# A change to a kernel

A Trainium2 kernel in raw Bass. Each change is traced through the code before it is run; then its result is given, and at the end why.

## The kernel

This version passes the check below. Parts that the changes do not touch are left out, as marked.

~~~python
from contextlib import ExitStack
import numpy as np
import concourse.bass as bass
from concourse import mybir
F32 = mybir.dt.float32
F32R = mybir.dt.float32r
BF16 = mybir.dt.bfloat16
I32 = mybir.dt.int32
ALU = mybir.AluOpType
ACT = mybir.ActivationFunctionType
X = mybir.AxisListType.X
P = 128
B, S, D = 8, 512, 128
NT = S // P
NH, HD = 16, 8
NG = NH // 4
NE, NS = 8, 64
N = NE * NS
# ... lines 19 to 22 left out
TS = 64
# ... lines 24 to 26 left out
QUARTER = NC // 4
# ... lines 28 to 38 left out
CREDIT = 1
# ... lines 40 to 43 left out
        self.engine = dict(uses)
# ... lines 45 to 50 left out
    def bank(self, use):
        return self.banks[self.order.index(use) % len(self.banks)]
# ... lines 53 to 56 left out
    def wait_free(self, pe, use, i):
        k = self.order.index(use) - len(self.banks)
        if k >= 0:
            before = self.order[k]
            pe.wait_ge(self.taken[self.engine[before]], CREDIT + self.emptied(before, i))
        else:
            for e, n in self.total.items():
                if n:
                    pe.wait_ge(self.taken[e], CREDIT + i * n)
# ... lines 66 to 70 left out
    def bank(self, use):
        return self.place[use]
    def wait_free(self, pe, use, now, before):
        k = [u for _, u in self.seq].index(use)
        for part, index in ((self.seq[:k], now), (self.seq, before)):
            for h, u in reversed(part):
                if h in index and self.place[u] == self.place[use]:
                    pe.wait_ge(h.taken[h.engine[u]], CREDIT + h.emptied(u, index[h]))
                    return
class Order:
    def __init__(self, eng, done, per, i, first):
        self.eng, self.sem, self.base, self.n, self.first, self.per = eng, done, i * per, 0, first, per
# ... lines 83 to 97 left out
def build(nc, A, out, taps=None):
    ctx = ExitStack()
    with ctx:
        def sb(name, shape, dt=F32):
            return ctx.enter_context(nc.sbuf_tensor(name, shape, dt))
        def sem(name):
            return ctx.enter_context(nc.semaphore(name))
        ps = ctx.enter_context(nc.psum_tensor("ps", [P, 8, 512], F32))
# ... lines 106 to 118 left out
        bias_o = sb("bias_o", [P, D])
        qk_gb = sb("qk_gb", [P, 4])
        slot_T = sb("slot_T", [P, N])
        gamma_x = sb("gamma_x", [P, 1])
        gamma_s = sb("gamma_s", [P, 1])
        e_w = sb("e_w", [P, HID + HC * D])
        e_w1 = e_w[:, 0:HID]
        e_w2 = e_w[:, HID:HID + HC * D].rearrange("p (c d) -> p c d", c=HC)
        w_mix = sb("w_mix", [P, QW])
        w_o1 = sb("w_o1", [P, D])
        ln12 = sb("ln12", [P, 2])
        late = sb("late", [P, 14 * HID])
# ... lines 131 to 136 stand in the diff
        kr = sb("kr", [P, NG, S], F32R)
        hilo = sb("hilo", [P, 2, 2, S], F32R)
# ... lines 139 to 171 left out
        p_mix_late = cm.take(3 * HD, TS)
# ... lines 173 to 191 left out
        c1 = Carve()
# ... lines 193 to 201 left out
        v_aug = c1.take(NT, NH, 32)
# ... lines 203 to 224 left out
        slots = c1.take(N)
# ... lines 226 to 228 left out
        heads_sq = qk_sq.rearrange("p t (w d) -> p (t w) d", d=HD)
# ... lines 230 to 232 left out
        x1T = c1.take(S)
        x2T = c1.take(S)
# ... lines 235 to 240 left out
        c0 = Carve(moe_at)
# ... lines 242 to 249 left out
        c2 = Carve()
# ... lines 251 to 257 left out
        c2.at = prob_at
# ... lines 259 to 277 left out
        h1 = c2.take(4, D)
        y3 = c2.take(4, D)
        y4 = c2.take(4, D)
        x3 = [c2.take(4, D) for _ in range(2)]
        x3_T = c2.take(S)
        x4 = c2.take(4, D)
        gate = c2.take(2, S)
        up = c2.take(2, S)
        w_s = [c2.take(QUARTER * HD, CH, HD + 1) for _ in range(2)]
        k_u = [c2.take(QUARTER * HD, HD, CH + 1) for _ in range(2)]
        live = [tile[:, :, :, CH].rearrange("p (c v) d -> p c v d", v=HD) for tile in k_u]
        v_neg = [tile[:, :, :, HD].rearrange("p (c v) j -> p c v j", v=HD) for tile in w_s]
        st_both = slot_T[:, 256:256 + 64].rearrange("p (k a b) -> p k a b", k=2, a=8)
# ... lines 291 to 296 stand in the diff
        w_loaded = sem("w_loaded")
        consts = sem("consts")
# ... lines 299 to 306 left out
        f_ready, f_act, f_dve = sem("f_ready"), sem("f_act"), sem("f_dve")
# ... lines 308 to 314 left out
        rep_loaded = [sem("rep_loaded_low"), sem("rep_loaded_high")]
# ... lines 316 to 324 left out
        last_loaded, last_added = sem("last_loaded"), sem("last_added")
# ... lines 326 to 328 left out
        norms_done, x2_added = sem("norms_done"), sem("x2_added")
# ... lines 330 to 343 left out
        l_squared, l_kb = sem("l_squared"), sem("l_kb")
# ... lines 345 to 347 left out
        setup_pool = sem("setup_pool")
        counted = [g_ready, g_act, tail_done, scan_done, w_placed, v_negated, f_ready, f_act, f_dve, pv_ready, pv_act, v_placed, front_done, x_loaded, x_biased, t_ready, t_act, t_dve, n_ready, n_act, n_dve, moe_done, rec_done, qk_squared, qk_normed, split_done, *split_stored, *rep_loaded, *max_placed, k_ready, k_dve, s_ready, s_taken, p_ready, p_taken, p_causal, x1_ready, xr_ready, top_ready, inv_ready, x2_ready, proj_stored, x2_stored, m_ready, m_act, m_dve, pairs_made, l_squared, l_kb, norms_done, x2_added, h_done, a1_ready, a1_act, a1_dve, a2_ready, a2_act, a2_dve, gated1, gated2, qk_made, qkd_done, om_made, om_summed, ln3_done, ln4_done, hn_done, x3_ready, x4_ready, stored, dve_done, *sc_loaded, pre_loaded, pre_stored, wy_done, *x2_loaded, h_added, h_squared, o_stored, o_loaded, hist_kept, x1_done]
        F = Handoff(f_ready, {"act": f_act, "dve": f_dve}, [],
# ... lines 351 to 354 left out
        N1 = Handoff(n_ready, {"act": n_act, "dve": n_dve}, [],
                     [(f"pv{g}", "dve") for g in range(NG)] + [("aT", "act"), ("ao", "dve"), ("x1T", "act")])
        T = Handoff(t_ready, {"act": t_act, "dve": t_dve}, [],
# ... lines 358 to 361 left out
        TL = Handoff(m_ready, {"act": m_act, "dve": m_dve}, [],
# ... lines 363 to 365 left out
        G = Handoff(g_ready, {"act": g_act}, [], [("x2T", "act")] + [(f"c{t}", "act") for t in range(NT)])
# ... lines 367 to 389 left out
        PU = len(p_units) // NG
        XL = Handoff(s_ready, {"dve": s_taken}, [], [(f"x{k}", "dve") for k in range(NX)])
        XE = Handoff(s_ready, {"dve": s_taken}, [], [(f"e{k}", "dve") for k in range(NX)])
# ... lines 393 to 400 left out
        turns = [u for _, u in seq if u not in beside]
        pairs = Ring(None, seq, {**{u: 2 * (k % 2) for k, u in enumerate(turns)}, **{u: 6 for u in beside}})
        assert len(turns) % 2 == 0
        shared = [(F, "xT", 7), (T, "L0", 5), (T, "L1", 7), (T, "L2", 4), (F, "qkv0", 5), (XE, beside[0], 7), (F, "qkv1", 4),
                  (F, "qkv2", 5), (XE, beside[1], 7), (F, "qkv3", 4), (T, "L3", 5), (XE, beside[2], 7), (T, "M0", 4),
# ... lines 406 to 421 stand in the diff
            if R is N1 and use == "x1T" and isinstance(b, int) and b == B - 1:
                return border_x1T
            if R is G and isinstance(b, int) and b >= B - 2:
                return border_proj[b][use]
            return ring.bank(use) if use in ring.place else R.bank(use)
        def moe_of(b):
            return (TL, 0) if isinstance(b, int) and b == B - 1 else (T, b)
# ... lines 429 to 457 left out
        def _(sp):
            def load(dst, src, loaded=w_loaded, **kw):
                sp.dma_start(dst, src, **kw).then_inc(loaded, 16)
            def load_x(b, first=False):
                if not first:
                    sp.wait_ge(x_biased, CREDIT + b)
                    sp.wait_ge(f_ready, CREDIT + F.filled("xT", b - 1))
# ... lines 465 to 490 left out
            sp.wait_ge(setup_pool, 4)
# ... lines 492 to 494 left out
            def replicate(b):
                def store_part(j, c, part):
                    sp.dma_start((q_rep, k_rep)[j][:, c, :, :], hilo[:, j, part, :].bitcast(F32)).then_inc(split_stored[j], 16)
                sp.wait_ge(f_dve, CREDIT + F.emptied("qT", b))
                store_part(0, 0, 0)
                store_part(0, 1, 0)
                sp.wait_ge(f_dve, CREDIT + F.emptied("kT", b))
# ... lines 502 to 507 left out
            def load_half(b, half):
                if b > 0:
                    sp.wait_ge(p_ready, CREDIT + (b - 1) * len(p_units) + (half + 1) * (len(p_units) // 2))
                for j, dst in enumerate((qr, kr)):
                    sp.wait_ge(split_stored[j], CREDIT + (b + 1) * 48)
                    gs = slice(2 * half, 2 * half + 2)
                    sp.dma_start(dst[:, gs, :].bitcast(F32),
                                 (q_rep, k_rep)[j].rearrange("(g h) c d t -> (h c d) g t", g=NG)[:, gs, :]) \
                        .then_inc(rep_loaded[half], 16)
            def place_maxima(b, h):
                sp.wait_ge((f_dve, k_dve)[h], CREDIT + (F.emptied("nm0", b), K.emptied("nm1", b))[h])
# ... lines 519 to 521 left out
            def store(b):
                sp.wait_ge(g_act, CREDIT + (b + 1) * len(G.order))
# ... lines 524 to 552 left out
            def turn(b, kept, tail, x):
# ... lines 554 to 559 left out
                if tail is not None:
                    store(tail)
                    store_x2(tail)
# ... lines 563 to 565 left out
                if tail is not None:
                    load_heads(tail)
            sp.wait_ge(f_dve, CREDIT + F.emptied("qT", 0))
            for c, part in ((0, 0), (1, 0)):
                sp.dma_start(q_rep[:, c, :, :], hilo[:, 0, part, :].bitcast(F32)).then_inc(split_stored[0], 16)
            sp.wait_ge(split_done, CREDIT + 1)
# ... lines 572 to 577 stand in the diff
            load_x(1)
            place_maxima(0, 0)
            turn(0, None, None, 2)
# ... lines 581 to 674 left out
        def _(g):
            g.memset(ident[:, :], 0.0).then_inc(setup_pool, 1)
            g.memset(mask_qk[:, :], 0.0).then_inc(setup_pool, 1)
            g.memset(ones_zeros[:, 0, :], 0.0).then_inc(setup_pool, 1)
            g.memset(ones_zeros[:, 1, :], 1.0).then_inc(setup_pool, 1)
            g.wait_ge(setup_pool, 4)
            g.affine_select(out=ident[:, :], in_=ident[:, :], compare_op=ALU.not_equal, fill=1.0,
                            base=0, pattern=[[-1, P]], channel_multiplier=1).then_inc(setup_pool, 1)
            g.affine_select(out=mask_qk[:, :], in_=mask_qk[:, :], compare_op=ALU.is_ge, fill=MASK,
# ... lines 684 to 692 stand in the diff
                g.tensor_tensor(qk_sq, qk, qk, ALU.mult).then_inc(qk_squared, 1)
            def low_part(b, j):
                g.wait_ge(f_dve, CREDIT + F.emptied(("qT", "kT")[j], b))
                g.tensor_tensor(hilo[:, j, 1, :], qk_T[:, j, :], hilo[:, j, 0, :].bitcast(F32), ALU.subtract) \
                    .then_inc(split_done, 1)
            def place_v(b):
                g.wait_ge(pv_ready, CREDIT + b * len(V.order))
                g.tensor_tensor(v_aug[:, :, :, 0:HD], v_new.rearrange("p t (h d) -> p t h d", d=HD),
                                v_aug[:, :, :, HD:HD + 1].broadcast_to([P, NT, NH, HD]), ALU.mult).then_inc(v_placed, 1)
            def add_bias(b, first=False):
                g.wait_ge(x_loaded, CREDIT + (b + 1) * 16)
                if not first:
                    g.wait_ge(n_dve, CREDIT + N1.emptied("ao", b - 1))
                g.tensor_tensor(xbo, xb, bias_o[:, :].unsqueeze(1).broadcast_to([P, NT, D]), ALU.add) \
                    .then_inc(x_biased, 1)
            def causal(b, gg, jt):
                g.wait_ge(p_taken, CREDIT + b * len(p_units) + gg * PU + 2 * jt + 2)
                g.sem_inc(p_arrived, 1)
# ... lines 711 to 713 left out
            def squares_heads(b, front):
                mix, _ = mix_of(b)
                if beside_last(b):
                    g.wait_ge(last_loaded, 32)
                else:
                    g.wait_ge(pre_loaded, CREDIT + (b + 1) * 32)
                if front is not None:
                    g.wait_ge(f_ready, CREDIT + F.filled("kT", front))
                qk_p = mix[:, 0:2 * HD, :].rearrange("p (w d) t -> p w t d", w=2)
                g.tensor_tensor(heads_sq.rearrange("p (w t) d -> p w t d", w=2), qk_p, qk_p, ALU.mult).then_inc(l_squared, 1)
            def scale_heads(b):
                p = heads
                r_q, r_k = p.r[:, 0:TS], p.r[:, TS:2 * TS]
                g.wait_ge(norms_done, CREDIT + (b + 1) * DVE_NORMS)
# ... lines 728 to 736 left out
                g.tensor_tensor(p.kd, p_mix[:, HD:2 * HD, :], r_k.unsqueeze(1).broadcast_to([P, HD, TS]), ALU.mult).then_inc(l_kb, 1)
# ... lines 738 to 745 left out
            def add_combined(b):
                g.wait_ge(t_act, CREDIT + T.emptied("mo", b))
# ... lines 748 to 774 left out
            def last_slot():
                for gg in range(NG):
                    for jt in range(NT):
                        causal(B - 1, gg, jt)
# ... lines 779 to 791 stand in the diff
            slot(0, None, 1, None)
            slot(1, 0, 2, None)
# ... lines 794 to 797 left out
            def out_products(t, h, q, x3_first):
                cs = slice(q * QUARTER, (q + 1) * QUARTER)
                half, hs = q // 2, slice(q % 2 * QUARTER, (q % 2 + 1) * QUARTER)
# ... lines 801 to 822 left out
            def normalise_h(t, h):
                g.wait_ge(h_done, CREDIT + (t + 1) * DVE_H)
                g.tensor_tensor(hn, h1, st_h[:, 3, :].unsqueeze(2).broadcast_to([P, 4, D]), ALU.mult).then_inc(hn_done, 1)
                g.tensor_tensor(x2t[h], x2t[h], h1, ALU.add).then_inc(x2_added, 1)
# ... lines 827 to 856 left out
        def _(pe):
# ... lines 858 to 872 left out
            def fill(use, turn):
                ring.wait_free(pe, use, *turn)
# ... lines 875 to 883 left out
            def project_qkv(b, turn, t):
                pe.wait_ge(f_act, CREDIT + F.emptied("xT", b))
# ... lines 886 to 891 left out
            def scores_for_maxima(b, use, turn):
                k = int(use[1:])
                if k in (0, NX // 2):
                    pe.wait_ge(rep_loaded[k * 2 // NX], CREDIT + (b + 1) * 32)
                it, pr, gs = x_units[k]
                pairs.wait_free(pe, use, *turn)
                at = pairs.bank(use)
                if use in beside:
                    ring.wait_free(pe, use, *turn)
# ... lines 901 to 910 left out
                for bank in banks:
                    last = pe.matmul(bank[:, :, it * P:w], ident_b[:, :],
                                     mask_qk[:, :].unsqueeze(1).broadcast_to([P, len(gs), P]), start=False, stop=True)
                last.then_inc(s_ready, 1)
            def idle_matmuls(n, bank=6):
                for _ in range(n):
                    pe.matmul(ps[:, bank, :], ident_b[:, :], mask_qk[:, :].unsqueeze(1).broadcast_to([P, 4, P]),
                              start=True, stop=True)
            def transpose_maxima(b, turn, h):
                pe.wait_ge(s_taken, CREDIT + b * NX + (h + 1) * (NX // 2))
                transposes(f"nm{h}", turn, [neg_max[:, 8 * h:8 * h + 8, :].rearrange("p h t -> p (h t)")]) \
# ... lines 922 to 927 stand in the diff
                        q = 2 * pr + n
                        rows = slice(32 * q, 32 * q + 32)
                        last = pe.matmul(ps[:, pairs.bank(f"s{k}") + n, 0:S - jt * P], kr[rows, gg, jt * P:(jt + 1) * P],
                                         qr[rows, gg, jt * P:S], start=True, stop=True)
                    last.then_inc(p_ready, 1)
            def products(b, gg, jt):
# ... lines 934 to 937 left out
                pe.wait_ge(p_causal, CREDIT + b * NG * NT + gg * NT + jt + 1)
                bank = ps[:, V.bank(f"pvT{gg}"), :]
# ... lines 940 to 948 left out
            def transpose_att(b, turn):
                pe.wait_ge(n_dve, CREDIT + N1.emptied(f"pv{NG - 1}", b))
                transposes("aT", turn, [att[:, t, :] for t in range(NT)]).then_inc(n_ready, 1)
            def project_att(b, turn):
                pe.wait_ge(n_act, CREDIT + N1.emptied("aT", b))
# ... lines 954 to 958 left out
            def transpose_x1(b, turn):
                pe.wait_ge(xr_ready, CREDIT + b + 1)
                transposes("x1T", turn, [xr[:, t, :] for t in range(NT)]).then_inc(n_ready, 1)
            def token_logits(b, turn, t):
                if t == 0:
                    pe.wait_ge(n_act, CREDIT + N1.emptied("x1T", b))
# ... lines 965 to 969 left out
            def transpose_combine(b, turn, t):
                pe.wait_ge(t_act, CREDIT + T.emptied(f"L{t}", b))
                transposes(f"cT{t}", turn, [comb[:, t, c * P:(c + 1) * P] for c in range(4)]).then_inc(t_ready, 1)
            def transpose_dispatch(b, turn, c):
                pe.wait_ge(t_act, CREDIT + T.emptied(f"M{c}", b))
                transposes(f"dT{c}", turn, [disp_T[:, c, t * P:(t + 1) * P] for t in range(NT)]).then_inc(t_ready, 1)
            def gather_slots(b, turn):
                pe.wait_ge(t_dve, CREDIT + T.emptied("dT3", b))
# ... lines 978 to 983 left out
            def transpose_slots(b, turn):
                pe.wait_ge(t_act, CREDIT + T.emptied("sn", b))
                transposes("slots", turn, [slots_n[:, c, :] for c in range(4)]).then_inc(t_ready, 1)
            def expert_hidden(b, turn, c):
                pe.wait_ge(t_act, CREDIT + T.emptied("slots", b))
                pe.matmul(fill(f"h{c}", turn), e_w1[:, c * P:(c + 1) * P], slots, start=True, stop=True) \
                    .then_inc(t_ready, 1)
            def expert_out(b, turn, ns):
                pe.wait_ge(t_act, CREDIT + T.emptied(f"h{HC - 1}", b))
# ... lines 993 to 999 left out
            def combine(b, turn, ts):
                pe.wait_ge(t_act, CREDIT + T.emptied("pr", b))
# ... lines 1002 to 1008 left out
            def transpose_x2(b, turn):
                pe.wait_ge(x2_ready, CREDIT + b + 1)
                transposes("x2T", turn, [y_sq[:, t, :] for t in range(NT)]).then_inc(g_ready, 1)
            def project(b, turn, j):
                pe.wait_ge(g_act, CREDIT + G.emptied("x2T", b))
# ... lines 1014 to 1016 left out
            def slot(b, moe, front, tail, before, last=False):
# ... lines 1018 to 1021 left out
                def early():
                    nonlocal early_at
                    if b is not None:
                        if early_at == X_LATE:
                            idle_matmuls(1)
# ... lines 1027 to 1031 left out
                    token_logits(moe, turn, 0)
                    token_logits(moe, turn, 1)
                early()
# ... lines 1035 to 1041 stand in the diff
                        if b is not None and gg < NG:
# ... lines 1043 to 1059 stand in the diff
                            if (gg, jt) in ((0, 0), (0, 1)):
                                project_qkv(front, turn, 2 * jt + 1)
                            if (gg, jt) == Q_TURNED:
# ... lines 1063 to 1099 left out
                        if b is not None and (gg, jt) == (4, 1):
                            turn_products(b, turn, 2)
                        if b is not None and gg >= 1:
# ... lines 1103 to 1123 stand in the diff
                        idle_matmuls(40)
                    transpose_x2(tail, turn)
                if chain_only:
                    idle_matmuls(4, 0)
                if b is not None:
                    project_att(b, turn)
                if chain_only:
                    idle_matmuls(2, 0)
# ... lines 1132 to 1146 left out
                for end, piece in zip(UNITS_TO, pieces):
# ... lines 1148 to 1150 left out
                    if end == X_AT and b is not None:
                        if front is not None and not filled:
                            idle_matmuls(2)
# ... lines 1154 to 1156 left out
                    elif filled and front is not None:
                        idle_matmuls(2)
                maxima_to(X_LATE)
                if front is not None and not filled:
                    idle_matmuls(4)
# ... lines 1162 to 1175 stand in the diff
            idle_matmuls(30, 3)
            pe.wait_ge(split_stored[1], CREDIT + 48)
            idle_matmuls(12, 3)
            for k in range(X_LATE):
                idle_matmuls(2, 4)
                scores_for_maxima(0, f"x{k}", first)
                if k == 3:
                    pe.wait_ge(w_final, 1)
                    turn_weights(6, [raw_slot[:, j, :] for j in range(4)]).then_inc(slot_turned, 1)
                if k == NM_AT:
# ... lines 1186 to 1191 left out
            with pe.Fori(0, B - 4) as i:
                slot(i + 3, i + 2, i + 4, i + 1, {N1: i + 2, K: i + 2, XE: i + 2, AS: i + 2, T: i + 1, F: i + 3, XL: i + 3, G: i})
            turn = slot(B - 1, B - 2, None, B - 3,
                        {N1: B - 2, K: B - 2, XE: B - 2, AS: B - 2, T: B - 3, F: B - 1, XL: B - 1, G: B - 4}, True)
# ... lines 1196 to 1203 left out
            def late_slot_logits(c):
                pe.matmul(late_bank(f"M{c}"), slot_T[:, c * P:(c + 1) * P], x1T, start=True, stop=True).then_inc(m_ready, 1)
            def late_token_logits(t):
                pe.matmul(late_bank(f"L{t}"), x1T[:, t * P:(t + 1) * P], slot_T[:, :], start=True, stop=True).then_inc(m_ready, 1)
# ... lines 1208 to 1210 left out
            def late_hidden(c):
                pe.matmul(late_bank(f"h{c}"), e_w1[:, c * P:(c + 1) * P], slots, start=True, stop=True).then_inc(m_ready, 1)
# ... lines 1213 to 1284 left out
            taken(TL, "cT0")
            late_project(B - 2, 3)
            taken(TL, "cT1")
            for n in range(4):
                for c in range(HC):
                    r = pe.matmul(late_bank("pr")[:, n * P:(n + 1) * P], h_T_late[:, c, n * P:(n + 1) * P], e_w2[:, c, :],
                                  start=(c == 0), stop=(c == HC - 1))
            r.then_inc(m_ready, 1)
            taken(TL, "cT3")
            taken(TL, "pr")
            for t in range(NT):
                for n in range(4):
# ... lines 1297 to 1303 stand in the diff
                taken(G, ("x2T", "c0", "c1", "c2")[j], B - 2)
                late_project(B - 1, j)
            pe.wait_ge(t_act, CREDIT + (B - 1) * T.total["act"])
            pe.wait_ge(t_dve, CREDIT + (B - 1) * T.total["dve"])
            pe.wait_ge(m_act, CREDIT + TL.total["act"])
            pe.wait_ge(m_dve, CREDIT + TL.total["dve"])
            pe.wait_ge(n_act, CREDIT + B * N1.total["act"])
            pe.wait_ge(n_dve, CREDIT + B * N1.total["dve"])
            pe.wait_ge(g_act, CREDIT + B * len(G.order))
            def transposes2(use, turn, srcs):
                ring2.wait_free(pe, use, *turn)
                bank = ps[:, ring2.bank(use), :]
# ... lines 1316 to 1417 left out
        def _(act):
# ... lines 1419 to 1429 left out
            def take_xT(b):
                act.wait_ge(qk_normed, CREDIT + b)
                take(F, "xT", b, xT, lambda p: p).then_inc(f_act, 1)
            def take_qkv(b, t):
# ... lines 1434 to 1437 left out
                act.activation(v_new[:, t, :], ps[:, ring.bank(f"qkv{t}"), 2 * D:3 * D], ACT.Copy).then_inc(f_act, 1)
            def exponential(b, gg, jt, pr):
# ... lines 1440 to 1448 left out
                act.activation(prob[:, gg % 2, 2 * pr:2 * pr + 2, p_off[jt]:p_off[jt] + w],
                               ps[:, bank:bank + 2, 0:w], ACT.Exp).then_inc(p_taken, 1)
            def take_products(b, gg):
                if gg >= 2:
                    act.wait_ge(n_ready, CREDIT + N1.filled(f"pv{gg - 2}", b))
                else:
                    act.wait_ge(n_ready, CREDIT + b * len(N1.order))
                take(V, f"pvT{gg}", b, pv_T[:, gg % 2, :], lambda p: p).then_inc(pv_act, 1)
            def take_logits(b, n, t):
                j, dst = {"L": (0, comb), "M": (1, disp_T)}[n]
                R, _ = moe_of(b)
                act.wait_ge(top_ready, CREDIT + b * 8 + 4 * (j if R is T else 1 - j) + t + 1)
                take(R, f"{n}{t}", b, dst[:, t, :], lambda p: p, ACT.Exp, bias=neg_top[:, j, t:t + 1],
                     accum_out=z_sum[:, j, t:t + 1]).then_inc(R.taken["act"], 1)
            def take_combine(b, t):
                R, _ = moe_of(b)
                take(R, f"cT{t}", b, comb_T[:, :, t * P:(t + 1) * P],
                     lambda p: p.rearrange("p (c s) -> p c s", c=4)).then_inc(R.taken["act"], 1)
            def take_gathered(b):
                R, _ = moe_of(b)
# ... lines 1469 to 1473 left out
            def take_slots(b):
                R, _ = moe_of(b)
                take(R, "slots", b, slots, lambda p: p, ACT.Identity, scale=gamma_x[:, 0:1]).then_inc(R.taken["act"], 1)
            def take_hidden(b, c):
                R, _ = moe_of(b)
                take(R, f"h{c}", b, (h_T if R is T else h_T_late)[:, c, :], lambda p: p, ACT.Gelu).then_inc(R.taken["act"], 1)
            def take_expert_out(b):
                R, _ = moe_of(b)
                take(R, "pr", b, done_e, lambda p: p.rearrange("p (c s) -> p c s", c=4)).then_inc(R.taken["act"], 1)
# ... lines 1483 to 1489 left out
            def take_att(b):
                take(N1, "aT", b, act_T, lambda p: p).then_inc(n_act, 1)
            def take_x2(b):
                take(G, "x2T", b, x2T, lambda p: p).then_inc(g_act, 1)
            def take_projections(b):
                act.wait_ge(proj_stored, CREDIT + b * 32)
                for j in range(3):
                    take(G, f"c{j}", b, proj[:, j, :], lambda p: p, ACT.Silu).then_inc(g_act, 1)
                take(G, "c3", b, beta_s, lambda p: p[0:NH, :], ACT.Tanh, scale=0.5).then_inc(g_act, 1)
            def take_x1(b):
                take(N1, "x1T", b, x1T, lambda p: p).then_inc(n_act, 1)
# ... lines 1501 to 1564 left out
            act.wait_ge(setup_pool, 7)
# ... lines 1566 to 1570 left out
            act.wait_ge(f_dve, CREDIT + F.emptied("kT", 0))
            for c, part in ((0, 0), (2, 0)):
                act.dma_start(k_rep[:, c, :, :], hilo[:, 1, part, :].bitcast(F32)).then_inc(split_stored[1], 16)
            act.wait_ge(split_done, CREDIT + 2)
# ... lines 1575 to 1580 stand in the diff
            act.wait_ge(setup_pool, 8)
            slot(0, None, 1, None)
            slot(1, 0, 2, None)
# ... lines 1584 to 1591 left out
            def make_x2(b):
                act.wait_ge(bias_made, b - B + 4)
                act.wait_ge(x2_stored, CREDIT + b * 16)
                normed(x2, y_moe, st_e).then_inc(x2_made, 1)
            def square_heads(b):
                act.wait_ge(norms_done, CREDIT + b * DVE_NORMS)
                mix, _ = mix_of(b)
                act.activation(heads_sq.rearrange("p (w t) d -> p w t d", w=2),
                               mix[:, 0:2 * HD, :].rearrange("p (w d) t -> p w t d", w=2), ACT.Square).then_inc(l_squared, 1)
# ... lines 1601 to 1623 left out
            make_x2(B - 2)
            take_expert_out(B - 1)
            act.wait_ge(pre_loaded, CREDIT + (B - 2) * 32)
            square_heads(B - 2)
# ... lines 1628 to 1635 stand in the diff
            def take_gu(t, last, c):
                if c >= 2:
# ... lines 1638 to 1762 left out
        def _(v):
# ... lines 1764 to 1799 left out
            def centre_weights(o):
# ... lines 1801 to 1806 left out
                v.tensor_copy(w_qkv[:, 2 * D:3 * D], ps[:, 6, 2 * D:3 * D]).then_inc(att_taken, 1)
# ... lines 1808 to 1817 left out
            def finish_weights(o):
                v.wait_ge(slot_turned, 1)
                v.wait_ge(w_final, 1)
                v.tensor_scalar(slot_T[:, :], ps[:, 6, :], gamma_s[:, 0:1], None, ALU.mult).then_inc(slot_taken, 1)
# ... lines 1822 to 1827 left out
            def norms(b, between=None):
# ... lines 1829 to 1834 left out
                v.tensor_tensor(qk_n.rearrange("p t (g d) -> p (t g) d", d=HD),
                                qk.rearrange("p t (g d) -> p (t g) d", d=HD),
                                qk_r.unsqueeze(2).broadcast_to([P, P, HD]), ALU.mult).then_inc(qk_normed, 1)
# ... lines 1838 to 1847 left out
            def maximum(b, use):
                k = int(use[1:])
                it, pr, gs = x_units[k]
# ... lines 1851 to 1861 left out
            def start_finish(b):
                o = Order(v, tail_done, DVE_TAIL, b, CREDIT - (NT if isinstance(b, int) and b == B - 1 else 0))
                if not isinstance(b, int) or b < B - 1:
                    v.wait_ge(moe_done, CREDIT + b + 1)
                moments(o, y_moe, bn1, st_e, NT)
                return o
            def make_rms(b, o):
                s = st_e
                o.mark(v.tensor_scalar(s[:, 3, :], s[:, 2, :], 1.0 + 1e-6, RSQRT_SCALE * LN_EPS * 1e-6, ALU.mult, ALU.add))
                o.step(v.tensor_scalar(s[:, 2, :], s[:, 2, :], RSQRT_SCALE * LN_EPS, None, ALU.add))
                rsqrt(o, s[:, 4:6, :], s[:, 2:4, :], s[:, 6:8, :])
                v.wait_ge(g_ready, CREDIT + b * len(G.order))
                apply(o, y_sq, y_moe, s, s[:, 5, :]).then_inc(x2_ready, 1)
            def centre_root(s):
                v.scalar_tensor_tensor(s[:, 3, :], s[:, 0, :], -1.0, s[:, 4, :], ALU.mult, ALU.mult).then_inc(bias_made, 1)
            def make_x2(b, o):
                v.wait_ge(x2_stored, CREDIT + b * 16)
                o.step(apply(o, x2, y_moe, st_e, st_e[:, 4, :]))
                o.end('DVE_TAIL')
            def finish(b):
                o = start_finish(b)
                make_rms(b, o)
                make_x2(b, o)
            def top(b, n, t):
                R, _ = moe_of(b)
                v.tensor_reduce(neg_top[:, "LM".index(n), t:t + 1], arrived(R, f"{n}{t}", b), X, ALU.max, negate=True) \
                    .then_inc(top_ready, 1)
            def take_dispatch(b, c):
                R, _ = moe_of(b)
                v.tensor_copy(disp[:, :, c * P:(c + 1) * P],
                              arrived(R, f"dT{c}", b).rearrange("p (t n) -> p t n", t=NT)).then_inc(R.taken["dve"], 1)
            def attend(b, g):
                pv = arrived(N1, f"pv{g}", b).rearrange("p (t h d) -> p t h d", t=NT, h=4)
                v.reciprocal(rec, pv[:, :, :, HD]).then_inc(rec_done, 1)
                v.wait_ge(rec_done, CREDIT + b * NG + g + 1)
                if g == 0:
                    v.wait_ge(n_ready, CREDIT + b * len(N1.order))
# ... lines 1899 to 1901 left out
                v.wait_ge(n_dve, CREDIT + N1.emptied(f"pv{g}", b))
            def add_combined(b):
                v.wait_ge(t_act, CREDIT + T.emptied("mo", b))
                v.wait_ge(x1_ready, CREDIT + b + 1)
                v.tensor_tensor(y_moe, y_moe, x1, ALU.add).then_inc(moe_done, 1)
            def residual(b, moe, front):
# ... lines 1908 to 1919 left out
                v.tensor_tensor(y1, arrived(N1, "ao", b).rearrange("p (t d) -> p t d", d=D), xbo, ALU.add).then_inc(n_dve, 1)
                v.wait_ge(n_dve, CREDIT + N1.emptied("ao", b))
# ... lines 1922 to 1929 left out
                if moe is not None:
                    v.wait_ge(t_ready, CREDIT + T.filled("sn", moe))
# ... lines 1932 to 1938 left out
            def norms_heads(b):
                p, (_, beta) = heads_of(b), mix_of(b)
                o = Order(v, norms_done, DVE_NORMS, b, CREDIT)
                v.wait_ge(l_squared, CREDIT + b + 1)
# ... lines 1943 to 1965 left out
            def scale_heads(b):
                p, (mix, beta) = heads_of(b), mix_of(b)
                r_q, r_k = p.r[:, 0:TS], p.r[:, TS:2 * TS]
                v.wait_ge(norms_done, CREDIT + (b + 1) * DVE_NORMS)
# ... lines 1970 to 1980 left out
                v.tensor_tensor(p.kd, mix[:, HD:2 * HD, :], r_k.unsqueeze(1).broadcast_to([P, HD, TS]), ALU.mult).then_inc(l_kb, 1)
# ... lines 1982 to 2001 left out
            def slot(b, moe, front, tail, pre, folded):
# ... lines 2003 to 2041 left out
                if moe is not None:
                    v.wait_ge(t_act, CREDIT + T.emptied("M3", moe))
# ... lines 2044 to 2072 left out
            def last_slot():
                b, moe, tail = B - 1, B - 2, B - 3
# ... lines 2075 to 2098 left out
                v.wait_ge(t_act, CREDIT + T.emptied("M3", moe))
                v.reciprocal(z_inv, z_sum).then_inc(inv_ready, 1)
                sum_scores(B - 5)
                apply_x1(moe)
                norms_heads(B - 4)
# ... lines 2104 to 2111 stand in the diff
                fold = fold_of(B - 4)
                advance(*fold, 4)
                attend(b, 3)
# ... lines 2115 to 2118 left out
            def add_last():
                b = B - 1
                mo = arrived(TL, "mo", b)
                v.wait_ge(inv_ready, CREDIT + B + 1)
                v.wait_ge(x1_ready, CREDIT + b + 1)
                for t in range(NT):
                    r = v.scalar_tensor_tensor(y_moe[:, t, :], mo[:, t * D:(t + 1) * D], z_inv[:, 0, t:t + 1], x1[:, t, :],
                                               ALU.mult, ALU.add)
                    if t < NT - 1:
                        r.then_inc(last_added, 1)
# ... lines 2129 to 2134 stand in the diff
                products = score_products(B - 4)
                top(last, "M", 0)
# ... lines 2137 to 2143 left out
                v.wait_ge(m_act, CREDIT + TL.emptied("M3", 0))
# ... lines 2145 to 2163 left out
                v.wait_ge(m_act, CREDIT + TL.emptied("L3", 0))
# ... lines 2165 to 2168 left out
                make_rms(last, o)
# ... lines 2170 to 2172 left out
                scale_queries(b)
                advance(*fold_of(b), DVE_WY + 1)
# ... lines 2175 to 2180 stand in the diff
                scale_queries(last)
                for _ in score_products(last):
# ... lines 2183 to 2188 stand in the diff
            take_qk_T(0, 0)
            take_qk_T(0, 1)
            v.wait_ge(split_done, CREDIT + 1)
            v.wait_ge(f_dve, CREDIT + F.emptied("kT", 0))
            v.tensor_tensor(hilo[:, 1, 1, :], qk_T[:, 1, :], hilo[:, 1, 0, :].bitcast(F32), ALU.subtract).then_inc(split_done, 1)
            v.wait_ge(proj_turned, 1)
            v.tensor_copy(w_out[:, :], ps[:, 3, 0:D]).then_inc(proj_taken, 1)
# ... lines 2196 to 2216 left out
            def scan(t, h, o):
                v.wait_ge(sc_loaded[h], CREDIT + (t - h) * 16 + 48)
                kt = s_kd[h].rearrange("p d (c j) -> p c d j", j=CH)
                for c in range(NC):
                    half, at = c // QUARTER % 2, c % QUARTER
# ... lines 2222 to 2238 left out
            def sum_out(t, half, r):
                if half == 0:
                    v.wait_ge(o_stored, CREDIT + t * 16)
                v.wait_ge(om_made, CREDIT + t * 8 + 4 * half + r + 1)
# ... lines 2243 to 2245 left out
            def residual_h(t, h, meanwhile):
                v.wait_ge(x2_loaded[h], CREDIT + (t - h) * 16 + 32)
                v.tensor_tensor(h1, arrived2(A1, "wo", t).rearrange("p (b d) -> p b d", d=D), x2t[h], ALU.add).then_inc(h_added, 1)
# ... lines 2249 to 2331 left out
DVE_NORMS = 12
# ... lines 2333 to 2350 left out
~~~

## The check

Each version is built for the chip and then run in the instruction-level simulator with its race detector on. The run must end, and the outputs must be finite and agree with the reference within bounds. A version can fail by a data race, a semaphore race, a deadlock, NaN or inf, wrong values, a read of memory that it has not written, or a refusal by the build. The simulator fills memory that was never written with NaN and refuses most reads of bytes that still belong to an earlier tile.

## Change 1, to the kernel above

~~~diff
--- before.py
+++ after.py
@@ -131,6 +131,7 @@
         f_s = sb("f_s", [P, 4, HC])
         f_s3 = sb("f_s3", [P, 1])
         warm = sb("warm", [P, 1])
+        blank = sb("blank", [P, P], BF16)
         ARENA = 36736
         arena = sb("arena", [P, ARENA])
         qr = sb("qr", [P, NG, S], F32R)
@@ -291,6 +292,7 @@
         st_h, st4 = st_both[:, 0], st_both[:, 1]
         st3 = slot_T[:, 320:352].rearrange("p (a b) -> p a b", a=8)
         w_att, w_gb, w_first, w_proj = sem("w_att"), sem("w_gb"), sem("w_first"), sem("w_proj")
+        blanked = sem("blanked")
         proj_turned, proj_taken, gb_scaled = sem("proj_turned"), sem("proj_taken"), sem("gb_scaled")
         att_turned, slot_turned, att_taken, slot_taken = (
             sem("att_turned"), sem("slot_turned"), sem("att_taken"), sem("slot_taken"))
@@ -406,16 +408,16 @@
                   (T, "M1", 5), (XE, beside[3], 7), (T, "M2", 4), (T, "M3", 5)]
         shared += [(hand, use, (7, 5, 4)[k % 3]) for k, (hand, use) in enumerate([
             (K, "nm1"), (T, "cT0"), (T, "cT1"), (F, "qT"), (F, "kT"), (T, "cT2"), (T, "cT3"), (N1, "pv0"), (T, "dT0"),
-            (T, "dT1"), (T, "dT2"), (T, "dT3"), (T, "sn"), (N1, "pv1"), (T, "slots"), (N1, "pv2"), (T, "h0"), (N1, "pv3"),
-            (T, "h1"), (N1, "aT"), (T, "h2"), (T, "h3"), (G, "x2T"), (N1, "ao"), (G, "c0"), (G, "c1"), (G, "c2"), (G, "c3"),
-            (T, "pr"), (T, "mo"), (F, "nm0"), (N1, "x1T")])]
+            (T, "dT1"), (T, "dT2"), (T, "dT3"), (T, "sn"), (N1, "pv1"), (T, "slots"), (N1, "pv2"), (T, "h0"), (N1, "pv3")])]
+        shared += [(T, "h1", 7), (T, "h2", 5), (N1, "aT", 7), (T, "h3", 4), (G, "x2T", 5), (N1, "ao", 7), (G, "c0", 4), (G, "c1", 5),
+                   (G, "c2", 7), (G, "c3", 4), (T, "pr", 5), (T, "mo", 7), (F, "nm0", 4), (N1, "x1T", 5)]
         ring = Ring(None, [(hand, use) for hand, use, _ in shared], {use: bank for _, use, bank in shared})
         border = {(TL, use): bank for use, bank in (
-            ("M0", 0), ("M1", 1), ("M2", 2), ("M3", 3), ("dT0", 6), ("dT1", 7), ("dT2", 0), ("dT3", 1), ("L0", 2), ("sn", 5),
-            ("L1", 3), ("L2", 6), ("slots", 7), ("L3", 0), ("h0", 1), ("h1", 2), ("h2", 3), ("h3", 5), ("cT0", 4), ("cT1", 6),
-            ("cT2", 7), ("cT3", 0), ("pr", 6), ("mo", 7))}
+            ("M0", 0), ("M1", 1), ("M2", 2), ("M3", 3), ("dT0", 6), ("dT1", 4), ("dT2", 0), ("dT3", 1), ("L0", 2), ("sn", 5),
+            ("L1", 3), ("L2", 6), ("slots", 4), ("L3", 0), ("h0", 1), ("h1", 2), ("h2", 3), ("h3", 5), ("cT0", 7), ("cT1", 6),
+            ("cT2", 4), ("cT3", 0), ("pr", 6), ("mo", 4))}
         border_x1T = 6
-        border_proj = {B - 2: {"x2T": 1, "c0": 2, "c1": 3, "c2": 5, "c3": 4}, B - 1: {"x2T": 0, "c0": 1, "c1": 2, "c2": 3, "c3": 5}}
+        border_proj = {B - 2: {"x2T": 1, "c0": 2, "c1": 3, "c2": 5, "c3": 7}, B - 1: {"x2T": 0, "c0": 1, "c1": 2, "c2": 3, "c3": 5}}
         def bank_of(R, use, b):
             if R is TL:
                 return border[TL, use]
@@ -572,6 +574,8 @@
             sp.dma_start(q_rep[:, 2, :, :], hilo[:, 0, 1, :].bitcast(F32)).then_inc(split_stored[0], 16)
             sp.wait_ge(split_stored[0], CREDIT + 48)
             for half in range(2):
+                if half == 1:
+                    sp.wait_ge(rep_loaded[0], CREDIT + 32)
                 gs = slice(2 * half, 2 * half + 2)
                 sp.dma_start(qr[:, gs, :].bitcast(F32), q_rep.rearrange("(g h) c d t -> (h c d) g t", g=NG)[:, gs, :]) \
                     .then_inc(rep_loaded[half], 16)
@@ -684,9 +688,8 @@
                             base=0, pattern=[[-1, P]], channel_multiplier=1).then_inc(setup_pool, 1)
             g.wait_ge(setup_pool, 6)
             g.tensor_copy(ident_b[:, :], ident[:, :]).then_inc(setup_pool, 1)
-            for x in counted:
+            for x in counted[:len(counted) // 2]:
                 g.sem_inc(x, CREDIT)
-            g.memset(v_aug, 1.0).then_inc(setup_pool, 1)
             def squares(b):
                 g.wait_ge(f_act, CREDIT + F.emptied(f"qkv{NT - 1}", b))
                 g.wait_ge(qk_normed, CREDIT + b)
@@ -779,13 +782,14 @@
                         if (gg, jt) == (0, 1):
                             squares_heads(B - 4, None)
                 squares_heads(B - 3, None)
-            g.wait_ge(setup_pool, 8)
             g.wait_ge(qk_normed, CREDIT)
             for t in range(NT):
                 g.wait_ge(f_act, CREDIT + F.emptied(f"qkv{t}", 0))
                 last = g.tensor_tensor(qk_sq[:, t, :], qk[:, t, :], qk[:, t, :], ALU.mult)
             last.then_inc(qk_squared, 1)
+            g.memset(v_aug, 1.0).then_inc(setup_pool, 1)
             low_part(0, 0)
+            g.wait_ge(setup_pool, 8)
             place_v(0)
             g.wait_ge(w_first, W_FIRST * 16)
             add_bias(0, True)
@@ -922,6 +926,8 @@
                     .then_inc((f_ready, k_ready)[h], 1)
             def scores(b, gg, jt, turn):
                 for k in range(gg * PU + 2 * jt, gg * PU + 2 * jt + 2):
+                    if k == PU + 3:
+                        idle_matmuls(2, ring.bank("nm1"))
                     _, _, pr = p_units[k]
                     pairs.wait_free(pe, f"s{k}", *turn)
                     for n in range(2):
@@ -1035,7 +1041,7 @@
                 if moe is not None:
                     token_logits(moe, turn, 2)
                 if b is not None:
-                    idle_matmuls(2 if front is not None else 6)
+                    idle_matmuls(2)
                     pe.wait_ge(max_placed[0], CREDIT + (b + 1) * 32)
                 for gg in range(NG + 1):
                     for jt in range(NT):
@@ -1043,17 +1049,31 @@
                             if (gg, jt) == (2, 0):
                                 pe.wait_ge(max_placed[1], CREDIT + (b + 1) * 32)
                             if (gg, jt) == (1, 1):
-                                idle_matmuls(3, ring.bank("nm1"))
+                                idle_matmuls(5, ring.bank("nm1"))
                             scores(b, gg, jt, turn)
+                        if b is not None and (gg, jt) == (NG, 0):
+                            if moe is not None:
+                                expert_hidden(moe, turn, 0)
+                            else:
+                                ring.wait_free(pe, "h0", *turn)
+                                idle_matmuls(3, ring.bank("h0"))
                         if b is not None and (gg, jt) == (NG, 2):
-                            ring.wait_free(pe, "h0", *turn)
-                            idle_matmuls(2, ring.bank("h0"))
+                            if moe is not None:
+                                expert_hidden(moe, turn, 1)
+                            else:
+                                idle_matmuls(2, ring.bank("h0"))
                         if front is not None and (gg, jt) in ((0, 0), (0, 1)):
                             project_qkv(front, turn, 2 * jt)
                         if moe is not None and (gg, jt) == (0, 2):
                             token_logits(moe, turn, 3)
                         if moe is not None and (gg, jt) == (0, 3):
                             slot_logits(moe, turn, 1)
+                        if front is None and moe is not None and (gg, jt) == (0, 0):
+                            ring.wait_free(pe, "L3", *turn)
+                            idle_matmuls(4, ring.bank("L3"))
+                        if front is None and moe is not None and (gg, jt) == (0, 2):
+                            ring.wait_free(pe, "M0", *turn)
+                            idle_matmuls(5, ring.bank("M0"))
                         if gg == 0:
                             early()
                         if front is not None:
@@ -1103,21 +1123,17 @@
                             if (gg, jt) == (1, 0):
                                 pe.wait_ge(v_placed, CREDIT + b + 1)
                             products(b, gg - 1, jt)
-                if moe is not None:
-                    expert_hidden(moe, turn, 0)
                 chain_only = b is not None and moe is None and tail is None
-                if chain_only:
-                    idle_matmuls(4, 0)
                 if b is not None:
+                    idle_matmuls(4 if chain_only else 2, 0)
                     turn_products(b, turn, 3)
                 if chain_only:
                     idle_matmuls(4, 0)
                 if moe is not None:
-                    expert_hidden(moe, turn, 1)
+                    expert_hidden(moe, turn, 2)
                 if b is not None:
                     transpose_att(b, turn)
                 if moe is not None:
-                    expert_hidden(moe, turn, 2)
                     expert_hidden(moe, turn, 3)
                 if tail is not None:
                     if moe is None:
@@ -1162,14 +1178,22 @@
                 return now
             first = ({F: 0, XL: 0}, {})
             pe.wait_ge(setup_pool, 7)
+            def blank_matmuls(n, bank):
+                for _ in range(n):
+                    pe.matmul(ps[:, bank, :], blank[:, :], blank[:, :].unsqueeze(1).broadcast_to([P, 4, P]), start=True, stop=True)
+            pe.wait_ge(blanked, 1)
+            blank_matmuls(7, 1)
             pe.wait_ge(w_att, 3 * 16)
             turn_weights(6, [raw_w[:, j, :] for j in range(3)]).then_inc(att_turned, 1)
+            blank_matmuls(2, 1)
             transpose_x(0, first)
+            blank_matmuls(3, 1)
             pe.wait_ge(att_taken, 1)
             for t in range(NT):
                 project_qkv(0, first, t)
             pe.wait_ge(w_proj, 16)
             turn_weights(3, [raw_w[:, 3, :]]).then_inc(proj_turned, 1)
+            blank_matmuls(24, 1)
             transpose_qk(0, first, 0)
             transpose_qk(0, first, 1)
             pe.wait_ge(proj_taken, 1)
@@ -1297,7 +1321,7 @@
                     r = pe.matmul(late_bank("mo")[:, t * P:(t + 1) * P], comb_T[:, n, t * P:(t + 1) * P], done_e[:, n, :],
                                   start=(n == 0), stop=(n == 3))
             r.then_inc(m_ready, 1)
-            idle_matmuls(30, border_proj[B - 1]["x2T"])
+            idle_matmuls(42, border_proj[B - 1]["x2T"])
             late_turn_x2(B - 1)
             taken(G, "x2T", B - 1)
             for j in range(4):
@@ -1575,6 +1599,8 @@
             act.dma_start(k_rep[:, 1, :, :], hilo[:, 1, 1, :].bitcast(F32)).then_inc(split_stored[1], 16)
             act.wait_ge(split_stored[1], CREDIT + 48)
             for half in range(2):
+                if half == 1:
+                    act.wait_ge(rep_loaded[0], CREDIT + 32)
                 gs = slice(2 * half, 2 * half + 2)
                 act.dma_start(kr[:, gs, :].bitcast(F32), k_rep.rearrange("(g h) c d t -> (h c d) g t", g=NG)[:, gs, :]) \
                     .then_inc(rep_loaded[half], 16)
@@ -1628,8 +1654,6 @@
             take_x2(B - 1)
             take_projections(B - 1)
             make_x2(B - 1)
-            act.wait_ge(last_loaded, 64)
-            square_heads(B - 1)
             def take2(H, use, t, dst, src=lambda p: p, func=ACT.Copy, **kw):
                 act.wait_ge(H.ready, CREDIT + H.filled(use, t))
                 return act.activation(dst, src(ps[:, ring2.bank(use), :]), func, **kw)
@@ -2104,8 +2128,10 @@
                 attend(b, 0)
                 for c in range(4):
                     take_dispatch(moe, c)
-                finish(tail)
+                o = start_finish(tail)
+                make_rms(tail, o)
                 attend(b, 1)
+                make_x2(tail, o)
                 scale_heads(B - 4)
                 scale_queries(B - 4)
                 attend(b, 2)
@@ -2129,6 +2155,11 @@
                 r.then_inc(m_dve, 1)
                 v.wait_ge(last_added, NT - 1)
                 v.wait_ge(m_dve, CREDIT + TL.emptied("mo", 0))
+            def square_last():
+                v.wait_ge(last_loaded, 64)
+                v.wait_ge(norms_done, CREDIT + (B - 1) * DVE_NORMS)
+                qk_p = p_mix_late[:, 0:2 * HD, :].rearrange("p (w d) t -> p w t d", w=2)
+                v.tensor_tensor(heads_sq.rearrange("p (w t) d -> p w t d", w=2), qk_p, qk_p, ALU.mult).then_inc(l_squared, 1)
             def border_tokens(fold):
                 b, last = B - 2, B - 1
                 advance(*fold, DVE_WY + 1)
@@ -2175,6 +2206,7 @@
                 for _ in score_products(b):
                     pass
                 sum_scores(b)
+                square_last()
                 norms_heads(last)
                 scale_heads(last)
                 advance(*fold_of(last), DVE_WY + 1)
@@ -2183,6 +2215,9 @@
                     pass
                 sum_scores(last)
             o = Order(v, setup_dve, DVE_SETUP, 0, 0)
+            v.memset(blank[:, :], 0.0).then_inc(blanked, 1)
+            for x in counted[len(counted) // 2:]:
+                v.sem_inc(x, CREDIT)
             centre_weights(o)
             norms(0)
             v.wait_ge(gb_scaled, 1)
~~~

### Trace

Step 1. Hunks in order.
- New SBUF tile `blank` [128,128] BF16 (256 bytes per partition).
- New semaphore `blanked`.
- `shared` tail after pv3 gets explicit banks; `border` and `border_proj` exchange 4 and 7.
- sp and act: half 1 of the first replication waits on `rep_loaded[0]`.
- Pool credits only the first half of `counted`; the v_aug memset moves later.
- PE: extra idles in bank nm1, h0/h1 moved to (NG,0)/(NG,2), new idles in L3 and M0 banks, bank 0 idles in every slot, h2/h3 regrouped.
- PE start: blank matmuls in bank 1. Border idle 30 becomes 42.
- act loses `square_heads(B - 1)`; DVE gains `square_last`, splits `finish(tail)`, writes `blank`, credits the second half.

Step 2. `blank`. DVE does `v.memset(blank[:, :], 0.0).then_inc(blanked, 1)`; PE does `pe.wait_ge(blanked, 1)` before reading. The stationary operand is 128x128 bf16, the moving one 4x128 = 512 columns, output 512 fp32 = 2 KiB, one bank. This obeys the Trainium skill's PSUM rule of one bank per matmul. The growth is 256 bytes; the total cannot be formed because several shapes are unprinted.

Step 3. Does anyone read bank 1 at start? Printed setup readers use bank 6 (weights, slot), bank 3 (proj), xT in 7, qkv in 5 and 4, qT in 7, kT in 5. The next writers of bank 1 are x units, on PE too. No reader is seen.

Step 4. Credits. Counting the list with its starred pairs gives 87 entries, so Pool credits 43, up to `inv_ready`, and DVE credits 44 from `x2_ready` on. The slices are disjoint and complete. Can a wait be met by real increments in place of the late credit? The DVE credits precede `centre_weights`, so every event that depends on DVE's first weight copy follows them. `qk_normed` is in Pool's half; `take_xT(0)` waits for CREDIT, and norms(0) needs the projections that follow, so its real increment cannot stand in for the credit.

Step 5. `setup_pool`. Counts are 4 memsets, 2 selects, 1 copy = 7, and the memset = 8. PE waits 7. act waits 7, later 8. Pool now reaches 8 after `qk_normed` and qkv0..3 emptied. act waits for `split_done` CREDIT + 2 before its wait for 8; `low_part(0, 0)` follows the memset and needs no act slot work. No cycle there. `place_v(0)` comes after `g.wait_ge(setup_pool, 8)`, so its read of column HD sees the ones.

Step 6. Replication. Half 0 adds 16 from sp and 16 from act, plus the credit = 33 = CREDIT + 32. Each queue issues its own half 0 before waiting. Could sp wait for act for ever? act's half 0 needs `split_done` at 3, made from Pool and DVE low parts, and its three stores; nothing from sp after this point. Later increments of `rep_loaded[0]` are behind `p_ready` for half the units, which needs act's exponentials, issued after act's wait. Both are ordered.

Step 7. Ring banks up to pv3: nm1 7, cT3 7, pv0 5, dT3 4, sn 7, pv1 5, slots 4, pv2 7, h0 5, pv3 4. h0 is now issued at (4,0), before pv2 at (4,1), though the sequence has pv2 first. h0 looks back in bank 5 and finds pv1; pv2 looks back in bank 7 and finds sn. Different banks, so the exchange does no harm, and T and N1 count on separate ready semaphores.

Step 8. Is slots filled before (4,0)? `expert_hidden` waits for `T.emptied("slots", b)`. The transpose call lies in omitted lines; the ring places it between pv1 and pv2. If it sat later in iteration (4,0), PE would stop. The printed lines do not show this; no fault can be claimed.

Step 9. The new tail: h1 7 waits pv2; h2 5 waits h0; aT 7 waits h1; h3 4 waits pv3; x2T 5 waits h2; ao 7 waits aT; c0 4 waits h3; c1 5 waits x2T; c2 7 waits ao; c3 4 waits c0; pr 5 waits c1; mo 7 waits c2; nm0 4 waits c3; x1T 5 waits pr. PE issues h1 at (4,2) after pv2, then pv3, h2, aT, h3, x2T. The order agrees within each bank. Each look-back was filled earlier in program order. At wraparound xT 7 finds mo, L0 5 finds x1T, L2 4 finds nm0.

Step 10. Idles. With no front, at (0,0) `wait_free(pe, "L3")` finds L0 in bank 5. At (0,2) M0 finds L2 in bank 4. Would the idle overwrite a filled M0? M1 is issued at the head of (0,3), L3 at the head of (0,2), and the sequence has a beside unit between L3 and M0. That unit belongs to `early()`, after the idle, so M0 should follow it. With no moe, h0's wait precedes idles in bank 5, and pv2 uses 7. The extra nm1 idles stand beside an existing one in bank 7 with only scores between them.

Step 11. Bank 0 before `turn_products(b, turn, 3)`: `products(b, 3, 3)` waited for `p_causal` of all 16 units, and those follow act's reads of the score pairs. Next-front units appear to come in the pieces after `project_att`. Clean.

Step 12. Border. Old last-slot users: bank 4 had c2, mo; bank 7 had c0, c3. New: bank 7 has c2, mo; bank 4 has c0, c3. The border table exchanges 4 and 7 in dT1, slots, cT0, cT2, mo and c3 of B-2. `taken(TL, "cT0")` precedes `late_project(B - 2, 3)` as printed neighbours; c3 and cT0 shared bank 4 and now share 7. The hand-written waits keep their meaning. The 42 idles stay in bank 0.

Step 13. `square_last` reads p_mix_late after `last_loaded` 64 and writes heads_sq after `norms_done` CREDIT + (B-1)*12, which covers norms of B-2 reading the old squares. `l_squared` still reaches CREDIT + B for `norms_heads(last)`. That call already depended on last_loaded 64 through act, so no new cycle. Both inputs are the same SBUF view, same quadrant. Removed with act's call are its waits on last_loaded and norms_done; whether later act writes leaned on them is in omitted lines.

Step 14. Split finish: `o` counts tail_done and attend uses rec_done and n_dve, so numbering holds. pv1 precedes x2T on PE, so attending before make_x2 blocks nothing. y_moe is rewritten only after later moe work.

Step 15. No printed line yields a fault. The riskiest new access is h0 at (4,0), closed for its bank by the look-back to pv1, with its slots source resting on the ring order; second is act's lost waits. The forecast is that the version will pass.

Verdict before the run: it passes the check (chance of passing: 75 in 100).

### Result

The version failed with a data race.

~~~text
PsumBankConflict: PSUM bank conflict (core 0): DVE READ(ps) and the earlier PE WRITE(ps) both use PSUM bank 4, partitions 0-31, and nothing orders them: the earlier instruction is PE instruction #209 and engine DVE is only synchronized with PE instructions through #199.
Prior Instruction I-1761 :  PE Matmult out=[dt.float32@ps_set+2048:[[4096, 128], [1, 512]]] in=[dt.bfloat16@mask_qk_set:[[128, 128], [0, 4], [1, 128]], dt.bfloat16@ident_b_set:[[128, 128], [1, 128]]] start_tensor_calc=True stop_tensor_calc=True tile_size=(128, 128) tile_position=(0, 0) 
Current Instruction I-8214 : DVE TensorCopy wait:S[f_ready]>=9 out=[dt.float32r@arena_set+35968:[[36736, 32], [1, 128]]] in=[dt.float32@ps_set+2048:[[4096, 32], [1, 128]]]  update:S[f_dve]++1
~~~

## Trying a fix

The message says that DVE reads bank 4 after waiting for `f_ready` at 9, while PE #209, a write from `ident_b` and `mask_qk`, is ordered only through #199. F's fills are xT, four qkv, qT, kT, nm0: eight plus CREDIT, so the read takes nm0. By the old `(7, 5, 4)[k % 3]`, nm0 had index 30 and bank 7; the changed tail `(F, "nm0", 4)` moves it to 4. The start-up loop still issues `idle_matmuls(2, 4)` in each turn, also after the maxima are transposed at `k == NM_AT`. These idles need a bank without a pending reader. Units x use banks 0 to 3, the slot weights 6, so 7, which nm0 left, serves and keeps the new ring. No other printed literal idle names bank 4.

~~~diff
--- before.py
+++ after.py
@@ -1202,5 +1202,5 @@
             idle_matmuls(12, 3)
             for k in range(X_LATE):
-                idle_matmuls(2, 4)
+                idle_matmuls(2, 7)
                 scores_for_maxima(0, f"x{k}", first)
                 if k == 3:
~~~

Bank 7 last held qT at start-up. PE passes `split_stored[1]` at CREDIT + 48 before the loop, and those stores follow DVE's emptying of kT, after `take_qk_T(0, 0)`, so the idles are ordered after qT's read. The nm0 read in bank 4 then meets no idle. No semaphore count or space total changes. The left-out lines of the loop could use bank 7, and a later fault of the large change may have been hidden; the second risk weighs more. Chance of passing: 77 in 100.

The patched version passed the check.

The run confirms that the idles in bank 7 remove the reported race and that no second fault stopped the check; the patched version was not run on a chip. The patch cures the fault: it adds no wait and keeps the new ring banks and all the idles. A wait of PE on `f_dve` for `CREDIT + F.emptied("nm0", 0)` before the later idles would also order them after DVE's copy; it was not run. The call that fills nm0 at start-up and DVE's copy of it stand in left-out lines, so their places follow from the message and from F's count. No hunk of the change was tested alone.

## Why change 1 failed

A ring's `wait_free` protects a use only from other uses of the ring; a matmul with a literal bank number needs a bank that holds no result still to be read, or some wait already passed that orders it after that read. Before the change nm0 and the idles were in separate banks, and that was the protection. The Trainium skill's PSUM page says that two engines in one bank and quadrant at once raise `PSUM_COLLISION` and the colliding reads return wrong data. With `start=True`, a late idle can also overwrite the maxima.

The trace in hindsight. Step 9 derived the deciding fact, "nm0 4 waits c3", but asked only who held bank 4 before nm0, never which writes outside the ring follow it. Step 10 examined the added idles and left out the unchanged one in the first maxima loop, which is printed with `if k == NM_AT:` after it. `idle_matmuls` contains no wait.

Step 12 compared old and new holders of banks 4 and 7 only for the last slot and the border, which have no front and so no nm0 fill. The same comparison was not made for the setup.

Step 3 asked who uses the bank of the new blank matmuls, yet the question was not put for idles already there. Step 15's "No printed line yields a fault" is false, since the new bank of nm0 and the idle that writes the same bank are both printed; it ranked h0 riskiest, on a different bank path.

To carry over. When a change moves a PSUM use to another bank, list every matmul with a hard-coded bank number, unchanged setup and idle matmuls included. Check that none can write the new bank between the fill and the end of its read.
